# A change to a kernel

A Trainium2 kernel in Tile. Each change is traced through the code before it is run; then its result is given, and at the end why.

## The inputs

From the reference program:

~~~python
kernel_name = 'mk_gnn_preln_d1_gnn_r8_884bc8'
~~~

The reference program's inputs, by name, type and shape:

~~~text
x: float32 [12500, 128]
src: int32 [400000]
dst: int32 [400000]
edge_attr_32: float32 [400000, 32]
edge_weight1: float32 [400000, 1]
node_vec1: float32 [12500, 1]
L0_gnn_w_src: float32 [128, 128]
L0_gnn_b_src: float32 [128]
L0_gnn_w_dst: float32 [128, 128]
L0_gnn_fc_w1: float32 [32, 64]
L0_gnn_fc_b1: float32 [64]
L0_gnn_fc_w2: float32 [64, 64]
L0_gnn_fc_b2: float32 [64]
L0_gnn_fc_w3: float32 [64, 128]
L0_gnn_fc_b3: float32 [128]
L0_gnn_w_sep: float32 [128, 256]
L0_gnn_b_sep: float32 [256]
L0_gnn_alpha_dot: float32 [1, 8, 16]
L0_gnn_w_proj: float32 [128, 128]
L0_gnn_b_proj: float32 [128]
~~~

## The kernel

This version passes the check below. Parts that the changes do not touch are left out, as marked.

~~~python
from contextlib import ExitStack
import numpy as np
import concourse.bass as bass
import concourse.tile as tile
from concourse import mybir
from concourse.bass import ds
from concourse.masks import make_identity
from concourse._compat import with_exitstack
F32 = mybir.dt.float32
BF16 = mybir.dt.bfloat16
F32R = mybir.dt.float32r
I32 = mybir.dt.int32
# ... lines 13 to 15 left out
PSUM = bass.MemoryType.PSUM
DRAM = bass.MemoryType.DRAM
P = 128
C = 128
H = 8
RAD = 32
BANK = 512
FC = 64
ROW = C + H
RESTART = -(2.0**126)
SKIP = 2.0**20
LN_EPS = 1e-5
RP = 125
TPI = 125
SORT_T = 25
CH = 4
GRP = 16
T = 128
TS = 4
SEC = T * TS
W = 64
PR = 2 * SEC
MP = 8
MQ = 2 * MP
LAG = 12
RAW = 4
AHEAD = 13
# ... lines 43 to 48 stand in the diff
    x, src, dst = a["x"], a["src"], a["dst"]
    ea, ew = a["edge_attr_32"], a["edge_weight1"]
    N, E = x.shape[0], src.shape[0]
    NB = -(-N // P)
    NT = E // P
    RC = E // RP
    NS = -(-E // SEC)
    NP = NS // 2
# ... lines 57 to 59 left out
    dram = ctx.enter_context(tc.tile_pool(name="dram", bufs=1, space=DRAM))
    const = ctx.enter_context(tc.tile_pool(name="const", bufs=1))
    t_src = dram.tile([N, C], F32, name="t_src")
    t_dst = dram.tile([N + W, C], F32, name="t_dst")
    agg = dram.tile([N + W, ROW], F32, name="agg")
    xb = dram.tile([N, C], F32, name="xb")
# ... lines 66 to 72 stand in the diff
    src_s = dram.tile([E, 1], I32, name="src_s")
    ew_s = dram.tile([E, 1], F32, name="ew_s")
# ... lines 75 to 81 stand in the diff
    XG = 14
    groups = [(t, min(t + XG, NF)) for t in range(0, NF, XG)]
    x_v = x[0:NF * P, :].rearrange("(p t) c -> p t c", t=NF)
# ... lines 85 to 91 left out
    ident = const.tile([P, P], F32, name="ident")
# ... lines 93 to 107 left out
    part8 = const.tile([P, 1], F32, name="part8")
    nc.vector.tensor_scalar(part8, part, float(H), None, op0=ALU.mult)
    spread = const.tile([MQ, P], BF16, name="spread")
    below = const.tile([MQ, P], F32, name="below")
    nc.vector.tensor_scalar(below, lane[:MQ, :], part8[:MQ], None, op0=ALU.subtract)
# ... lines 113 to 118 stand in the diff
    def zero(i, z):
        av = agg[0:N, :].rearrange("(p t) c -> p (t c)", p=RP)
        nc.sync.dma_start(out=av[:, i * zc * ROW:(i + 1) * zc * ROW], in_=z)
        if i == 0:
            nc.sync.dma_start(out=agg[N:N + W, :], in_=z[:W, 0:ROW])
    NZ = N // RP // zc
    def mark():
        with tc.tile_pool(name="mark", bufs=1) as mp:
# ... lines 127 to 146 left out
    with tc.tile_pool(name="node", bufs=2) as np_, tc.tile_pool(name="node1", bufs=1) as n1, \
            tc.tile_pool(name="node_ps", bufs=2, space=PSUM) as nps, tc.manual_schedule():
# ... lines 149 to 165 left out
        CC = E // P
# ... lines 167 to 172 left out
        eb = n1.tile([P, NS, 2], I32, name="eb")
# ... lines 174 to 177 left out
        b_n, dot, heads, w1, b1, w2, b2, w3, b3, w_a, b_a, w_v, w_proj, b_out, b_v = wt.values()
        def load_targets():
            nc.sync.dma_start(out=cur[:, 1:CC + 1], in_=dst.rearrange("(p c) -> p c", p=P))
            at = dst[CC - 1:CC]
            with nc.allow_non_contiguous_dma(reason="single targets"):
# ... lines 183 to 191 left out
                nc.sync.dma_start(out=ends[h:NH, 16, :], in_=bass.AP(
                    at.tensor, at.offset, [[1, 1], [E - 1 - (NS - 1) * SEC, 2]]))
                at = dst[SEC:SEC + 1]
                nc.sync.dma_start(out=nexts[0:h], in_=bass.AP(at.tensor, at.offset, [[17 * SEC, h], [SEC, 17]]))
                at = dst[(h * 17 + 1) * SEC:(h * 17 + 1) * SEC + 1]
# ... lines 197 to 203 stand in the diff
        EARLY = (-(-2 * NS // P) - 2) * (P // 2)
        def load_limits():
            with nc.allow_non_contiguous_dma(reason="single targets"):
                at = dst[done(U0) * SEC:done(U0) * SEC + 1]
                nc.sync.dma_start(out=lim[:, 0:UNITS], in_=bass.AP(at.tensor, at.offset, [[1, 1], [8 * SEC, UNITS]]))
# ... lines 209 to 214 stand in the diff
                ap = a[name]
                if name == "b_src":
# ... lines 217 to 259 left out
            pt = nps.tile([P, 4, P], F32, name="pt")
# ... lines 261 to 321 left out
            pt = nps.tile([P, 4, P], F32, name="pt")
# ... lines 323 to 333 left out
        def falls(j):
            s0, s1 = j * CC // 4, (j + 1) * CC // 4
            nc.vector.tensor_tensor(gt[:, s0:s1], cur[:, s0:s1], cur[:, s0 + 1:s1 + 1], op=ALU.is_gt)
        def fits():
# ... lines 338 to 346 left out
            for o in range(0, CC, BANK):
                w = min(BANK, CC - o)
                nc.tensor.matmul(tot[:, :w], ones_b, gt[:, o:o + w], start=(o == 0), stop=False,
                                 skip_group_check=True)
# ... lines 351 to 363 stand in the diff
            nc.vector.tensor_copy(bad, sum_)
            nc.sync.dma_start(out=ends_d[:, 1:2 * NS + 1].rearrange("o (p c) -> (o p) c", p=NH),
                              in_=ends.rearrange("p s i -> p (s i)"))
            none = n1.tile([1, 2], I32, name="none")
# ... lines 368 to 377 left out
        NE = 2 * NS
        NC = -(-NE // P)
# ... lines 380 to 388 left out
        def places():
            on = n1.tile([NC, P], F32, name="on")
            nc.vector.tensor_tensor(on, to[:, 0, :], to[:, 1, :], op=ALU.is_equal)
            nc.vector.scalar_tensor_tensor(on, on, SKIP, to[:, 0, :], op0=ALU.mult, op1=ALU.add)
            pt = nps.tile([P, NC], F32, name="pb", bufs=1)
# ... lines 394 to 400 stand in the diff
        bare = const.tile([P, ROW], F32, name="bare")
        nc.vector.memset(bare, 0.0)
        bvb = n1.tile([C, P], F32, name="bvb")
        def spans():
            nc.vector.tensor_sub(far, eb[:, :, 1], eb[:, :, 0])
            for f in range(2):
                q = slice(f * W, (f + 1) * W)
# ... lines 408 to 416 stand in the diff
            nc.vector.tensor_add(b_out, pv[:, 0, :], b_out)
            nc.tensor.transpose(pv[:, 1, :], bvb, ident)
# ... lines 419 to 425 stand in the diff
        past = n1.tile([1, NX + 1 - E], BF16, name="past")
        def marks(j):
            s_ = slice(j * CC // 4, (j + 1) * CC // 4)
# ... lines 429 to 445 left out
        for i in range(Q):
# ... lines 447 to 472 left out
                raw_scales(i // 4 - 2, i // 4 - 1)
            if i == 19:
# ... lines 475 to 480 stand in the diff
            q = i - (Q - 10)
            products(i, 1)
# ... lines 483 to 490 left out
    def edges(src_r, ew_r, ea_t, key):
        dst_r = dstp[1:E + 1, :].rearrange("(t p) o -> t (p o)", p=P)
        nxt_r = dstp[2:E + 2, :].rearrange("(t p) o -> t (p o)", p=P)
        group = f"scatter_{key}"
        with tc.tile_pool(name=f"idx_{key}", bufs=1) as ip, \
                tc.tile_pool(name=f"ld_{key}", bufs=3) as lp, \
                tc.tile_pool(name=f"gt_{key}", bufs=4) as gp, \
                tc.tile_pool(name=f"sb_{key}", bufs=2) as sp, \
# ... lines 499 to 531 left out
                gs = gp.tile([P, CH, C], F32, name="gs")
# ... lines 533 to 673 left out
    def sort():
# ... lines 675 to 678 left out
        T = SORT_T
        with tc.tile_pool(name="so1", bufs=1) as k1, tc.tile_pool(name="so2", bufs=2) as k2, \
                tc.tile_pool(name="so_ps", bufs=1, space=PSUM) as kp:
# ... lines 682 to 689 left out
            above = k1.tile([P, P], F32, name="above")
# ... lines 691 to 737 left out
            with tc.For_i(0, NT // T, 1, name="place") as it:
# ... lines 739 to 743 left out
                for t in range(T):
                    lo, hi = digits(cols, t)
                    lp = kp.tile([P, P], F32, name="lp")
# ... lines 747 to 751 left out
                    at = k2.tile([P, NB], F32, name="at")
# ... lines 753 to 768 left out
                    for table, row, q in ((ea_s, e_t[:, t, :], 0), (ew_s, cols[:, 4, t:t + 1], 0),
                                          (src_s, ids[:, 1, t:t + 1], 0), (dstp, ids[:, 0, t:t + 1], 1)):
                        nc.gpsimd.indirect_dma_start(
                            out=table[:, :], in_=row, in_offset=None,
                            out_offset=bass.IndirectOffsetOnAxis(ap=pos[:, q:q + 1], axis=0))
    def windows():
# ... lines 775 to 779 left out
        with tc.tile_pool(name="ps", bufs=1, space=PSUM) as pp, \
                tc.manual_schedule(), ExitStack() as held, ExitStack() as work:
            lp = held.enter_context(tc.tile_pool(name="ld", bufs=2, side="right"))
            sp = work.enter_context(tc.tile_pool(name="wk2", bufs=2))
            bank = pp.tile([P, BANK], F32, name="misc")
# ... lines 785 to 792 stand in the diff
                ns = -(-n // TS)
                ri = lp.tile([P, 2, P], I32, name="ri")
                rb = lp.tile([P, 1], I32, name="rb")
# ... lines 796 to 811 left out
                rel[u] = sp.tile([P, T], F32, name="rel")
# ... lines 813 to 837 left out
                w_g[k] = lp.tile([P, PR], F32, name="w_b", bufs=3)
# ... lines 839 to 846 left out
            def split_md(k, i):
                if i == 0:
                    m3[k] = lp.tile([P, 2, C], F32R, name="m3")
                    nc.scalar.copy(m3[k][:, 0, :], md[k])
                else:
                    nc.vector.tensor_sub(m3[k][:, 1, :], md.pop(k), m3[k][:, 0, :])
            def gather(k, f):
# ... lines 854 to 860 stand in the diff
                for t in range(tiles(k, f)):
                    nc.gpsimd.indirect_dma_start(
                        out=gs[:, t, :], out_offset=None, in_=t_src[:, :],
                        in_offset=bass.IndirectOffsetOnAxis(ap=idx[:, t0 + t:t0 + t + 1], axis=0))
                gath[k, f] = gs
            def e_T(k):
                eTs[k] = sp.tile([P, 2 * T], F32, name="eT")
                nc.vector.transpose(eTs[k], e_g.pop(k))
            def mlp1(k):
                p1 = [pp.tile([P, 2 * T], F32, name="m1"), half[:, 0:2 * T]]
# ... lines 871 to 873 left out
                h1s[k] = sp.tile([P, 2, 2 * T], F32, name="h1")
# ... lines 875 to 877 left out
                p2 = pp.tile([P, 2, BANK], F32, name="p3")
# ... lines 879 to 889 left out
                ohT[k] = sp.tile([P, SEC], F32R, name="ohT")
# ... lines 891 to 893 left out
                p3s[k] = pp.tile([C, 2, BANK], F32, name="p3")
# ... lines 895 to 928 left out
            def alphas(k, f):
                pa = pp.tile([C, SEC], F32, name="pa")
# ... lines 931 to 934 left out
                return pa[:, 0:n], sl[:, 0:n]
            def alphas_sum(k, f, pa, sl):
                al = sp.tile([C, SEC], F32, name="al", bufs=6)[:, 0:tiles(k, f) * T]
                nc.vector.scalar_tensor_tensor(al, pa, 0.25, sl, op0=ALU.mult, op1=ALU.add)
# ... lines 939 to 964 stand in the diff
                    S_all[m] = sp.tile([P, SEC], F32, name="S")
                    at = sc_d[m % 2][0]
                    at = bass.AP(at.tensor, at.offset, [[32 * SEC, MQ], [SEC, H], [1, SEC]])
                    nc.sync.dma_start(out=S_all[m], in_=at)
            def load_sm(m):
                sms[m] = sp.tile([MQ, SEC + 1], BF16, name="sm")
                at = same[0:1, m * MQ * SEC:m * MQ * SEC + 1]
# ... lines 972 to 978 stand in the diff
                nc.vector.tensor_tensor_scan(Ms[m][:, 0, :], spread_marks(m, 0), S_all[m], RESTART,
                                             op0=ALU.add, op1=ALU.max)
            def softmax_down(m):
                M = Ms[m]
                nc.vector.tensor_tensor_scan(M[:, 1, ::-1], spread_marks(m, 1)[:, ::-1], M[:, 0, ::-1], RESTART,
                                             op0=ALU.add, op1=ALU.max)
            def softmax_exp(m):
                Ps[m] = sp.tile([P, SEC], F32, name="Pr", bufs=1)
                nc.scalar.activation(Ps[m], Ms[m][:, 0, :], AF.Exp)
            def softmax_sub(m):
# ... lines 989 to 1001 stand in the diff
                t0 = i * (TS // 2)
                for t in range(TS // 2):
                    nc.tensor.transpose(pt[:, t, :], Ps[m][:, (t0 + t) * T:(t0 + t + 1) * T], ident)
# ... lines 1005 to 1015 stand in the diff
                t0 = c % 16 * 8
                nc.vector.tensor_tensor(
                    ohs[c][:, :, 0:W - 1], lane[:T, 0:W - 1].unsqueeze(1).to_broadcast([T, 8, W - 1]),
                    loc[:, t0:t0 + 8].unsqueeze(2).to_broadcast([T, 8, W - 1]), op=ALU.is_equal)
# ... lines 1020 to 1023 left out
            def values(c, f):
                V = pp.tile([T, TS, C], F32, name="V") if c < NP - LAG else \
                    pp.tile([T, TS, C], F32, name=f"pm{f}")
                n = tiles(c, f)
# ... lines 1028 to 1034 stand in the diff
                    Pem[c // MP][:, 0:n, q, :].unsqueeze(3).to_broadcast([T, n, H, C // H]))
            def sums(c):
                acc = half[:, 0:ROW]
                for t in range(TS):
# ... lines 1039 to 1046 left out
                accs[c] = ob
            def store_win(c):
                nc.sync.dma_start(out=win[c * P:(c + 1) * P, :], in_=accs[c])
# ... lines 1050 to 1073 stand in the diff
                nc.vector.tensor_mul(q, q, r[:n].unsqueeze(3).to_broadcast([n, 4, H, C // H]))
            def unit_turn(u, pool, bank):
                n, g = unit_rows(u)[2], gu.pop(u)
# ... lines 1077 to 1083 stand in the diff
                py = pp.tile([P, 4, C], F32, name=bank)
                for t in range(4):
                    nc.tensor.matmul(py[:n, t, :], qT[:, t, :n], w_proj, start=True, stop=True)
                pys[u] = py
            def unit_out(u):
                n0, n1, n = unit_rows(u)
                y = xs.pop(u)
                nc.vector.tensor_add(y[:n], pys.pop(u)[:n], y[:n])
                nc.sync.dma_start(out=out[n0:n1, :].rearrange("(p t) c -> p t c", t=4), in_=y[:n])
            LAST_M = (NP - 1) // MP
# ... lines 1094 to 1097 left out
            def width(g):
                return min(P, NE - g * P)
# ... lines 1100 to 1103 left out
                nodes[g] = sp.tile([P, P + 2], I32, name="node", bufs=2)
                nc.sync.dma_start(out=nodes[g][:, 0:w + 2], in_=ends_d[0:1, e0:e0 + w + 2].to_broadcast([P, w + 2]))
            def block_load(g):
                w, e0 = width(g), g * P
                if g not in nodes:
                    block_nodes(g)
# ... lines 1110 to 1116 stand in the diff
                rrs[g] = sp.tile([P, ROW], F32, name="rr", bufs=1)
                for i in range(2):
                    nc.sync.dma_start(out=rrs[g][i * q:(i + 1) * q, :], in_=rows_w[s:s + q, i * (W - 1), :])
            def block_maxima(g):
                w, node = width(g), nodes.pop(g)
# ... lines 1122 to 1132 left out
            def block_factors(g):
                w, up, mx = width(g), ups[g], mxs[g][:, 0:width(g)]
                de = des[g] = sp.tile([P, P], F32, name="de", bufs=2)[:, 0:w]
                nc.vector.tensor_add(de, up[:, 0:w], cuts.pop(g)[:, 0:w])
                nc.vector.tensor_sub(de, de, up[:, 1:1 + w])
                nc.vector.tensor_sub(mx, mx, up[:, 1:1 + w])
            def block_exp(g):
                nc.scalar.activation(des[g], des[g], AF.Exp)
                mx = mxs[g][:, 0:width(g)]
                nc.scalar.activation(mx, mx, AF.Exp)
            def block_columns(g):
                w, rr = width(g), rrs.pop(g)
                rx = sp.tile([P, C], F32, name="rx", bufs=1)
                nc.scalar.copy(rx[:w].rearrange("p (h k) -> p h k", h=H),
                               rr[:w, C:ROW].unsqueeze(2).to_broadcast([w, H, C // H]))
                pt = small()
                nc.tensor.transpose(pt[:, 0, 0:w], rr[:w, 0:C], ident[:w, :w])
                nc.tensor.transpose(pt[:, 1, 0:w], rx[:w, :], ident[:w, :w])
                mx = mxs.pop(g)
                nc.vector.tensor_mul(mx[:, 1:w:2], mx[:, 1:w:2], differ.pop(g)[:, 1:w:2])
                tots[g] = [sp.tile([P, P], F32, name=n, bufs=2) for n in ("rn", "rd")]
                for k, r in enumerate(tots[g]):
                    nc.vector.tensor_mul(r[:, 0:w].rearrange("p (s i) -> p i s", i=2),
                                         pt[:, k, 0:w].rearrange("p (i s) -> p i s", i=2),
                                         mx[:, 0:w].rearrange("p (s i) -> p i s", i=2))
            def block_totals(g):
                w, de = width(g), des.pop(g)
                for k, r in enumerate(tots[g]):
                    nc.vector.tensor_tensor_scan(r[:, 0:w], de, r[:, 0:w],
                                                 tots[g - 1][k][:, P - 1:P] if g else 0.0, op0=ALU.mult, op1=ALU.add)
            def block_quotients(g):
                w = width(g)
                qe[g] = sp.tile([P, P], F32, name="qe", bufs=1)
                q = qe[g][:, 0:w]
                nc.vector.tensor_scalar(q, tots[g][1][:, 0:w], 1e-16, None, op0=ALU.add)
                nc.vector.reciprocal(q, q)
                nc.vector.tensor_mul(q, q, tots[g][0][:, 0:w])
            def block_rows_out(g, ob):
                w = width(g)
                po = small().rearrange("p k q -> p (k q)")
                nc.tensor.matmul(po[:w, 0:C], qe.pop(g)[:, 0:w], w_proj, start=True, stop=True)
                nc.vector.tensor_add(ob[:w, :], po[:w, 0:C], b_out[:w])
            def block_out(g):
                ob = sp.tile([P, C], F32, name="obk", bufs=1)
                block_rows_out(g, ob)
                nc.sync.dma_start(out=obs_d[g * P:(g + 1) * P, :], in_=ob)
# ... lines 1179 to 1185 stand in the diff
                tc.add_to_no_dep_group("combined", st.ins)
# ... lines 1187 to 1198 stand in the diff
            def has(k):
                return 0 <= k < NP
# ... lines 1201 to 1204 left out
                load_w(k)
            def step(k):
# ... lines 1207 to 1213 stand in the diff
                    prep_load(0)
                if has(k + 2) and k >= 0:
                    load_w(k + 2)
                if has(k + 4) and k + 4 >= 2:
                    load_md(k + 4)
                if k % 2 and k >= -1 and has(k + 3):
# ... lines 1220 to 1226 stand in the diff
                if k == 4:
                    prep_make(0)
                if k % 16 == 7 and has(k + 9):
# ... lines 1230 to 1247 left out
                if has(k):
                    sources(k, 0)
                if has(k + 2):
# ... lines 1251 to 1256 stand in the diff
                    alphas_sum(k - 1, 0, *sl)
                if has(k + 2):
# ... lines 1259 to 1273 left out
                if has(c - 1):
                    sums(c - 1)
                    if k >= NP:
                        if k == NP + LAG:
# ... lines 1278 to 1285 stand in the diff
                    scores(k - 2)
                if k == NP:
# ... lines 1288 to 1303 left out
                if has(k - 1) and k < NP:
                    alphas_sum(k - 1, 1, *sl)
                if k == NP:
                    nc.scalar.activation(warm, eps[0:1, :], AF.Exp)
# ... lines 1308 to 1313 stand in the diff
                    softmax_T(m - 1, 0)
                if has(k + 1):
                    mlp2(k + 1)
                if has(k - MP):
# ... lines 1318 to 1324 left out
            last = NC - 1
            for k in range(-5, NP):
                step(k)
                if k == NP - 4:
                    block_load(last - 1)
                if k == NP - 2:
                    block_maxima(last - 1)
# ... lines 1332 to 1348 stand in the diff
                for i in range(2):
                    nc.sync.dma_start(out=rrs[last][i * q:(i + 1) * q - 2, :],
                                      in_=rows_w[s:s + q - 2, i * (W - 1), :])
            def last_rows_2():
                q = width(last) // 2
                for i in range(2):
# ... lines 1355 to 1371 stand in the diff
            for k in range(NP, NP + LAG + 1):
# ... lines 1373 to 1393 stand in the diff
    def load_xb(x_fin):
        for t0, t1 in groups:
# ... lines 1396 to 1399 left out
    def final(fp, x_fin, turned, product):
        ends_q = [1, 3] + list(range(6, Q, 3)) + [Q]
        parts = [(quads[a][0], quads[b - 1][1]) for a, b in zip([0] + ends_q, ends_q)]
        at = [next(j for j, (t0, t1) in enumerate(parts) if t0 <= q0 < t1) for q0, _ in quads]
        gs, qTs = {}, {}
        def load_g(j):
            t0, t1 = parts[j]
            gs[j] = fp.tile([P, t1 - t0, ROW], F32, name=f"g{j}", bufs=1)
# ... lines 1408 to 1430 left out
            qTs[i] = fp.tile([P, 4, P], F32, name="qT")
# ... lines 1432 to 1445 left out
        made = 0
# ... lines 1447 to 1457 left out
    with fit.Else():
        with tc.tile_pool(name="none", bufs=1) as op:
# ... lines 1460 to 1468 left out
        with tc.tile_pool(name="bias", bufs=1) as op:
            bias = op.tile([RP, C], F32, name="bias")
# ... lines 1471 to 1484 left out
        with tc.tile_pool(name="fin_b", bufs=3) as fp, tc.tile_pool(name="fin1_b", bufs=1) as f1, \
                tc.tile_pool(name="fin_ps", bufs=2, space=PSUM) as fps, tc.manual_schedule():
# ... lines 1487 to 1489 left out
            final(fp, x_fin, lambda i: fps.tile([P, 4, P], F32, name="pt"),
                  lambda i: fps.tile([P, 4, C], F32, name="py"))
# ... lines 1492 to 1522 left out
~~~

## The check

Each version is built for the chip and then run in the instruction-level simulator with its race detector on. The run must end, and the outputs must be finite and agree with the reference within bounds. A version can fail by a data race, a semaphore race, a deadlock, NaN or inf, wrong values, a read of memory that it has not written, or a refusal by the build. The simulator fills memory that was never written with NaN and refuses most reads of bytes that still belong to an earlier tile. Tile gives a tile its slot at its first write; tiles of one tag take their slots in the order in which the code first writes them, while other ready work may be reordered; a deadlock over slots is found when the kernel is built.

## Change 1, to the kernel above

~~~diff
--- before.py
+++ after.py
@@ -43,6 +43,8 @@
 UNIT = 512
 UNITS = 23
 U0 = 306
+DIRECT = 13
+GSB = 5
 @with_exitstack
 def gnn_kernel(ctx: ExitStack, tc: tile.TileContext, a: dict, out: bass.AP):
     nc = tc.nc
@@ -66,7 +68,8 @@
     win = dram.tile([NS * W, ROW], F32, name="win")
     obs_d = dram.tile([2 * NS, C], F32, name="obs_d")
     ends_d = dram.tile([1, 2 * NS + 2], I32, name="ends_d")
-    max_d = dram.tile([H, 2 * NS], F32, name="max_d")
+    MW = 2 * MQ * -(-NP // MP)
+    max_d = dram.tile([H, MW], F32, name="max_d")
     sc_d = [dram.tile([MP // 2, P, SEC], F32, name=f"sc_d{i}") for i in range(2)]
     dstp = dram.tile([E + 2, 1], I32, name="dstp")
     same = dram.tile([1, NX + 1], BF16, name="same")
@@ -75,7 +78,9 @@
     ea_s = dram.tile([E, RAD], F32, name="ea_s")
     def done(k):
         return 2 * (k - LAG - 2) + 2
-    assert done(U0 + 4 * (UNITS - 1)) < NS and UNITS * UNIT + P * 4 >= N - UNIT
+    D = NP - DIRECT
+    IN_AGG = done(U0 + 4 * (UNITS - 1)) // 2
+    assert D < IN_AGG and done(U0 + 4 * (UNITS - 1)) < NS and UNITS * UNIT + P * 4 >= N - UNIT
     NF = N // P
     tail = N - NF * P
     assert NB == NF + 1
@@ -113,6 +118,9 @@
     above = const.tile([MQ, P], F32, name="above")
     nc.vector.tensor_scalar(above, below, 0.0, None, op0=ALU.is_ge)
     nc.vector.scalar_tensor_tensor(spread, below, float(H), above, op0=ALU.is_lt, op1=ALU.mult)
+    spread4 = const.tile([MQ, P], BF16, name="spread4")
+    nc.vector.tensor_copy(spread4.rearrange("i (j b h) -> i j b h", j=4, b=4),
+                          spread.rearrange("i (b j h) -> i j b h", b=4, j=4))
     zc = 5
     assert N % RP == 0 and N // RP % zc == 0
     base = const.tile([1, 2, NP], I32, name="base")
@@ -197,7 +205,7 @@
                 nc.sync.dma_start(out=nexts[h:NH, 0:16], in_=bass.AP(at.tensor, at.offset, [[1, 1], [SEC, 16]]))
         nexts = n1.tile([NH, 17], I32, name="nexts")
         nc.vector.memset(nexts, 0)
-        lim = n1.tile([1, UNITS + 2], I32, name="lim")
+        lim = n1.tile([1, UNITS + 3], I32, name="lim")
         thr = n1.tile([1, UNITS], F32, name="thr")
         nc.gpsimd.iota(thr, pattern=[[UNIT, UNITS]], base=UNIT, channel_multiplier=0,
                        allow_small_or_imprecise_dtypes=True)
@@ -209,6 +217,7 @@
                 nc.sync.dma_start(out=lim[:, UNITS:UNITS + 1], in_=dst[EARLY * SEC:EARLY * SEC + 1].unsqueeze(0))
                 nc.sync.dma_start(out=lim[:, UNITS + 1:UNITS + 2],
                                   in_=dst[(NS - 1) * SEC:(NS - 1) * SEC + 1].unsqueeze(0))
+                nc.sync.dma_start(out=lim[:, UNITS + 2:UNITS + 3], in_=dst[2 * D * SEC:2 * D * SEC + 1].unsqueeze(0))
         def weights_list():
             pairs = []
             for name, t in wt.items():
@@ -351,13 +360,15 @@
             nc.tensor.matmul(tot[:, 0:1], cnt, ones[:, 0:1], start=False, stop=True, skip_group_check=True)
             sum_ = n1.tile([1, 1], F32, name="sum_")
             nc.vector.tensor_reduce(sum_, tot, AX.X, ALU.add)
-            miss = n1.tile([1, UNITS + 3], F32, name="miss")
+            miss = n1.tile([1, UNITS + 4], F32, name="miss")
             nc.vector.tensor_tensor(miss[:, 0:UNITS], lim[:, 0:UNITS], thr, op=ALU.is_lt)
             nc.vector.tensor_scalar(miss[:, UNITS:UNITS + 1], lim[:, UNITS:UNITS + 1], float(UNITS * UNIT), None,
                                     op0=ALU.is_ge)
             nc.vector.tensor_scalar(miss[:, UNITS + 1:UNITS + 2], lim[:, UNITS + 1:UNITS + 2], float(N - W + 1), None,
                                     op0=ALU.is_lt)
             nc.vector.tensor_copy(miss[:, UNITS + 2:UNITS + 3], ends[0:1, 0, 0:1])
+            nc.vector.tensor_scalar(miss[:, UNITS + 3:UNITS + 4], lim[:, UNITS + 2:UNITS + 3], float(UNITS * UNIT),
+                                    None, op0=ALU.is_gt)
             more_ = n1.tile([1, 1], F32, name="more_")
             nc.vector.tensor_reduce(more_, miss, AX.X, ALU.add)
             nc.vector.tensor_add(sum_, sum_, more_)
@@ -394,7 +405,10 @@
             nc.tensor.transpose(pt, on, ident[:NC, :NC])
             nc.vector.tensor_copy(ids, pt)
         w_score = const.tile([C, C], F32, name="w_score")
-        w_s = const.tile([C, 32], F32, name="w_s")
+        w_s4 = const.tile([C, 4, 32], F32, name="w_s4")
+        w_s = w_s4[:, 0, :]
+        w_all = n1.tile([C, 32], F32, name="w_all")
+        ids_d = const.tile([P, DIRECT], I32, name="ids_d")
         b_s = const.tile([P, 1], F32, name="b_s")
         tgt = const.tile([P, NP], F32, name="tgt")
         far = const.tile([P, NS], BF16, name="far")
@@ -408,9 +422,27 @@
                 nc.vector.tensor_scalar(tgt[q, :], eb[q, f::2, 0], part[q, :], float(f * W),
                                         op0=ALU.add, op1=ALU.subtract)
             nc.vector.tensor_scalar(w_score, heads, dot, 0.8, op0=ALU.mult, op1=ALU.mult)
-            nc.vector.memset(w_s, 0.0)
-            nc.vector.tensor_copy(w_s[:, 0:H], w_score[:, 0:C:C // H])
+            nc.vector.memset(w_s4, 0.0)
+            for b in range(4):
+                nc.vector.tensor_copy(w_s4[:, b, b * H:(b + 1) * H], w_score[:, 0:C:C // H])
+                nc.vector.tensor_copy(w_all[:, b * H:(b + 1) * H], w_score[:, 0:C:C // H])
             nc.vector.tensor_copy(bvb, b_v.to_broadcast([C, P]))
+        def direct_ids():
+            nodes_d = n1.tile([P, 3, DIRECT], F32, name="nodes_d")
+            hide = n1.tile([P, DIRECT], F32, name="hide")
+            nc.vector.memset(nodes_d, SKIP)
+            for f in range(2):
+                q = slice(f * W, (f + 1) * W)
+                for e, s0, i in ((0, 2 * D + f, 0), (1, 2 * D + f, 1), (2, 2 * D + f + 1, 0)):
+                    n = len(range(s0, NS, 2))
+                    nc.vector.tensor_copy(nodes_d[q, e, 0:n], eb[q, s0::2, i])
+            t = tgt[:, D:NP]
+            nc.vector.tensor_tensor(hide, t, nodes_d[:, 2, :], op=ALU.is_ge)
+            for e in range(2):
+                nc.vector.tensor_tensor(nodes_d[:, e, :], t, nodes_d[:, e, :], op=ALU.is_equal)
+                nc.vector.tensor_add(hide, hide, nodes_d[:, e, :])
+            nc.vector.scalar_tensor_tensor(hide, hide, SKIP, t, op0=ALU.mult, op1=ALU.add)
+            nc.vector.tensor_copy(ids_d, hide)
         def cuts():
             pv = nps.tile([P, 4, P], F32, name="pt")
             nc.tensor.matmul(pv[:, 0, :], bvb, w_proj, start=True, stop=True)
@@ -419,7 +451,7 @@
             nc.vector.tensor_scalar(bare[:, 0:C], pv[:, 1, :], -1e-16, None, op0=ALU.mult)
             pb = nps.tile([P, 1], F32, name="pb", bufs=1)
             for j in range(4):
-                nc.tensor.matmul(pb[32 * j:32 * j + 32, :], w_s, b_a, start=True, stop=True)
+                nc.tensor.matmul(pb[32 * j:32 * j + 32, :], w_all, b_a, start=True, stop=True)
             nc.vector.tensor_scalar(b_s, pb, 0.25, None, op0=ALU.mult)
             places()
         sm = n1.tile([P, CC], BF16, name="sm")
@@ -475,6 +507,8 @@
                 spans()
             if i == 21:
                 cuts()
+            if i == 22:
+                direct_ids()
         for t in range(Q, 4 * RQ):
             raw_gather(t)
         for i in range(Q - 10, Q):
@@ -785,8 +819,9 @@
             warm = sp.tile([1, 1], F32, name="warm", bufs=1)
             half = bank[:, 0:BANK // 2]
             prep, d_g, w_g, md, gath = {}, {}, {}, {}, {}
-            eTs, h1s, h2s, ohT, m3, mTs, als, S_all, sms, Ps, Pem, pvx, ohs, accs, xs, Ms, pms, p3s, rads, rel, locs, made, gu, qTs, pys = (
-                {} for _ in range(25))
+            dqs, eTs, h1s, h2s, ohT, m3, mTs, als, S_all, sms, Ps, Pem, pvx, ohs, accs, xs, Ms, pms, p3s, rads, rel, locs, made, gu, qTs, pys = (
+                {} for _ in range(26))
+            ready, late_out = [], []
             def prep_load(u):
                 t0 = u * P
                 n = min(P, NT - t0)
@@ -854,7 +889,7 @@
                 if k < RAW:
                     return
                 gs = early[k][:, f * SEC:(f + 1) * SEC].rearrange("p (t c) -> p t c", c=C) if k < AHEAD else \
-                    lp.tile([P, TS, C], F32, name=f"gs{f}", bufs=5)
+                    lp.tile([P, TS, C], F32, name=f"gs{f}", bufs=GSB)
                 u = k // 16
                 idx = prep[u]
                 t0 = (k % 16 * 2 + f) * TS
@@ -939,26 +974,26 @@
                 als[2 * k + f] = al
             def scores(k):
                 ps = pp.tile([P, SEC], F32, name="m1")
+                m, b = k // MP, k % MP // 2
                 js = range(4 if has(k) else 2)
                 ns = [tiles(k - 1 + j // 2, j % 2) * T for j in js]
                 for j in js:
-                    nc.tensor.matmul(ps[32 * j:32 * j + 32, 0:ns[j]], w_s, als.pop(2 * k - 2 + j),
-                                     start=True, stop=True)
-                Sp = sp.tile([P, SEC], F32, name="Sp")
-                m, b = k // MP, k % MP // 2
+                    nc.tensor.matmul(ps[32 * j:32 * j + 32, 0:ns[j]], w_s4[:, b if m == LAST_M else 0, :],
+                                     als.pop(2 * k - 2 + j), start=True, stop=True)
                 if m == LAST_M:
                     if b == 0:
                         S_all[m] = sp.tile([P, SEC], F32, name="S")
-                        nc.vector.memset(S_all[m], 0.0)
-                    for j0 in range(0, len(ns), 2):
-                        for n0, n1, j1 in ((0, ns[j0 + 1], j0 + 2), (ns[j0 + 1], ns[j0], j0 + 1)):
-                            if n0 < n1:
-                                q = slice(32 * j0, 32 * j1)
-                                nc.scalar.activation(Sp[q, n0:n1], ps[q, n0:n1], AF.Identity, bias=b_s[q], scale=1.0)
+                        nc.scalar.activation(S_all[m], ps, AF.Identity, bias=b_s, scale=1.0)
+                        return
+                    S = S_all[m]
+                    if min(ns) == SEC:
+                        nc.vector.tensor_add(S, ps, S)
+                        return
                     for j in js:
-                        q = 32 * b + H * j
-                        nc.scalar.dma_start(out=S_all[m][q:q + H, 0:ns[j]], in_=Sp[32 * j:32 * j + H, 0:ns[j]])
+                        q = slice(32 * j, 32 * j + 32)
+                        nc.vector.tensor_add(S[q, 0:ns[j]], ps[q, 0:ns[j]], S[q, 0:ns[j]])
                     return
+                Sp = sp.tile([P, SEC], F32, name="Sp", bufs=1)
                 nc.scalar.activation(Sp, ps, AF.Identity, bias=b_s, scale=1.0)
                 nc.sync.dma_start(out=sc_d[m % 2][b], in_=Sp)
                 if b == MP // 2 - 1:
@@ -972,7 +1007,7 @@
                 nc.sync.dma_start(out=sms[m], in_=bass.AP(at.tensor, at.offset, [[SEC, MQ], [1, SEC + 1]]))
             def spread_marks(m, o):
                 pt = pp.tile([P, SEC], F32, name="m1")
-                nc.tensor.matmul(pt, spread, sms[m][:, o:o + SEC], start=True, stop=True)
+                nc.tensor.matmul(pt, spread4 if m == LAST_M else spread, sms[m][:, o:o + SEC], start=True, stop=True)
                 return pt
             def softmax_up(m):
                 Ms[m] = sp.tile([P, 2, SEC], F32, name="M", bufs=1)
@@ -989,13 +1024,27 @@
                 M = Ms[m]
                 nc.vector.tensor_sub(M[:, 0, :], S_all[m], M[:, 1, :])
                 with nc.allow_non_contiguous_dma(reason="the maxima at the sections' ends"):
-                    n = min(MQ, NS - m * MQ)
-                    whole = MQ if n == MQ else n - 1
-                    for e, q0, q1, o in ((0, 0, n, 0), (1, 0, whole, SEC - 1),
-                                         (1, whole, n, E - 1 - (NS - 1) * SEC)):
+                    if m == LAST_M:
+                        at = max_d[0:1, 0:1]
+                        n = NS - m * MQ - 1
+                        j, b = n % 4, n // 4
+                        assert b == 3
+                        both = sp.tile([P, 2], F32, name="both", bufs=1)
+                        nc.vector.tensor_copy(both, M[:, 1, 0:SEC:SEC - 1])
+                        q = 32 * j + b * H
+                        ends_m = [(i, 0, 4 - (i == j), 2, both[32 * i:32 * i + (4 - (i == j)) * H, :]) for i in range(4)]
+                        ends_m += [(j, b, b + 1, 1, both[q:q + H, 0:1])]
+                        for j0, b0, b1, w, ap in ends_m:
+                            nc.sync.dma_start(out=bass.AP(at.tensor, at.offset + (m * MQ + 4 * b0 + j0) * 2,
+                                                          [[8, b1 - b0], [MW, H], [1, w]]), in_=ap)
+                        o = E - 1 - (NS - 1) * SEC
+                        nc.sync.dma_start(out=bass.AP(at.tensor, at.offset + (m * MQ + 4 * b + j) * 2 + 1,
+                                                      [[MW, H], [1, 1]]), in_=M[q:q + H, 1, o:o + 1])
+                        return
+                    for e, q0, q1, o in ((0, 0, MQ, 0), (1, 0, MQ, SEC - 1)):
                         if q1 > q0:
                             at = max_d[0:1, (m * MQ + q0) * 2 + e:(m * MQ + q0) * 2 + e + 1]
-                            at = bass.AP(at.tensor, at.offset, [[2, q1 - q0], [2 * NS, H], [1, 1]])
+                            at = bass.AP(at.tensor, at.offset, [[2, q1 - q0], [MW, H], [1, 1]])
                             nc.sync.dma_start(out=at, in_=M[q0 * H:q1 * H, 1, o:o + 1])
             def softmax_T(m, i):
                 pt = half[:T, :].rearrange("p (t q) -> p t q", t=TS // 2)
@@ -1005,11 +1054,13 @@
                 if i == 0:
                     Pem[m] = sp.tile([T, TS, MQ, H], F32, name="Pem")
                 nc.scalar.copy(Pem[m][:, t0:t0 + TS // 2].rearrange("p t q h -> p t (q h)"), pt)
+            def place_of(c, f):
+                q = c % MP * 2 + f
+                return q if c // MP < LAST_M else 4 * (q % 4) + q // 4
             def weights(c):
                 pvx[c] = sp.tile([T, 2, TS, ROW], F32, name="pvx")
-                q = c % MP * 2
                 for f in range(2):
-                    nc.scalar.copy(pvx[c][:, f, :, C:ROW], Pem[c // MP][:, :, q + f, :])
+                    nc.scalar.copy(pvx[c][:, f, :, C:ROW], Pem[c // MP][:, :, place_of(c, f), :])
             def one_hot(c):
                 loc = locs[c // 16]
                 ohs[c] = sp.tile([T, 8, W], F32, name="oh", bufs=2)
@@ -1028,7 +1079,7 @@
                 for t in range(n):
                     o = f * SEC + t * T
                     nc.tensor.matmul(V[:, t, :], mTs[c][:, o:o + T], w_v, start=True, stop=True)
-                q = c % MP * 2 + f
+                q = place_of(c, f)
                 nc.vector.tensor_mul(
                     pvx[c][:, f, 0:n, 0:C].rearrange("p t (h k) -> p t h k", h=H),
                     V[:, 0:n, :].rearrange("p t (h k) -> p t h k", h=H),
@@ -1050,24 +1101,55 @@
             def store(c, f):
                 at = nc.sync.value_load(base[0:1, f, c:c + 1])
                 nc.sync.dma_start(out=agg[ds(at, W - 1), :], in_=accs[c][f * W:(f + 1) * W - 1, :])
+            def direct_quotients(c):
+                o = accs[c]
+                rd = sp.tile([P, H], F32, name="dr")
+                nc.vector.tensor_scalar(rd, o[:, C:ROW], 1e-16, None, op0=ALU.add)
+                nc.vector.reciprocal(rd, rd)
+                dqs[c] = sp.tile([P, C], F32, name="dq")
+                nc.vector.tensor_mul(dqs[c].rearrange("p (h k) -> p h k", h=H),
+                                     o[:, 0:C].rearrange("p (h k) -> p h k", h=H),
+                                     rd.unsqueeze(2).to_broadcast([P, H, C // H]))
+            def direct_turn(c):
+                pys[c] = pp.tile([P, 2, BANK], F32, name="p3")
+                nc.tensor.transpose(pys[c][:, 0, 0:P], dqs.pop(c), ident)
+                qTs[c] = sp.tile([P, C], F32, name="dT")
+                nc.scalar.copy(qTs[c], pys[c][:, 0, 0:P])
+            def direct_out(c):
+                py = pys.pop(c)[:, 1, 0:C]
+                nc.tensor.matmul(py, qTs.pop(c), w_proj, start=True, stop=True)
+                y = xw_at(c)
+                nc.vector.tensor_add(y, py, y)
+                ready.append(c)
+                if late_out:
+                    direct_scatter()
+            def direct_scatter():
+                for c in ready:
+                    st = nc.gpsimd.indirect_dma_start(
+                        out=out[:, :], in_=xw_at(c), in_offset=None,
+                        out_offset=bass.IndirectOffsetOnAxis(ap=ids_d[:, c - D:c - D + 1], axis=0),
+                        bounds_check=N - 1, oob_is_err=False)
+                    tc.declare_no_dep(st.ins, group="combined", reason="each node's row is written once")
+                    tc.add_to_no_dep_group("combined", st.ins)
+                ready.clear()
             def unit_rows(u):
                 n0, n1 = u * UNIT, min((u + 1) * UNIT, N)
                 assert (n1 - n0) % 4 == 0
                 return n0, n1, (n1 - n0) // 4
             def load_unit(u, pool):
                 n0, n1, n = unit_rows(u)
-                gu[u] = pool.tile([P, 4, ROW], F32, name="gu", bufs=1 if u < UNITS else 2)
-                (nc.gpsimd if u == UNITS - 1 else nc.sync).dma_start(out=gu[u][:n], in_=agg[n0:n1, :].rearrange("(p t) c -> p t c", t=4))
+                gu[u] = pool.tile([P, 4, ROW], F32, name="gu", bufs=1)
+                nc.sync.dma_start(out=gu[u][:n], in_=agg[n0:n1, :].rearrange("(p t) c -> p t c", t=4))
             def load_x(u, pool):
                 n0, n1, n = unit_rows(u)
-                xs[u] = pool.tile([P, 4, C], F32, name="xs", bufs=1 if u < UNITS else 2)
-                (nc.gpsimd if u >= UNITS - 1 else nc.sync).dma_start(out=xs[u][:n], in_=x[n0:n1, :].rearrange("(p t) c -> p t c", t=4))
+                xs[u] = pool.tile([P, 4, C], F32, name="xs", bufs=1)
+                (nc.scalar if u == UNITS - 1 else nc.sync).dma_start(out=xs[u][:n], in_=x[n0:n1, :].rearrange("(p t) c -> p t c", t=4))
             def unit_bias(u):
                 n = unit_rows(u)[2]
                 nc.vector.tensor_add(xs[u][:n], xs[u][:n], b_out[:n].unsqueeze(1).to_broadcast([n, 4, C]))
             def unit_quotients(u, pool):
                 n, g = unit_rows(u)[2], gu[u]
-                r = pool.tile([P, 4, H], F32, name="ru", bufs=1 if u < UNITS else 2)
+                r = pool.tile([P, 4, H], F32, name="ru", bufs=1)
                 nc.vector.tensor_scalar(r[:n], g[:n, :, C:ROW], 1e-16, None, op0=ALU.add)
                 nc.vector.reciprocal(r[:n], r[:n])
                 q = g[:n, :, 0:C].rearrange("p t (h k) -> p t h k", h=H)
@@ -1077,7 +1159,7 @@
                 pt = pp.tile([P, 4, P], F32, name=bank)
                 for t in range(4):
                     nc.tensor.transpose(pt[:, t, :n], g[:n, t, 0:C], ident[:n, :n])
-                qTs[u] = pool.tile([P, 4, P], F32, name="qT", bufs=1 if u < UNITS else 2)
+                qTs[u] = pool.tile([P, 4, P], F32, name="qT", bufs=1)
                 nc.scalar.copy(qTs[u][:, :, :n], pt[:, :, :n])
             def unit_product(u, bank):
                 n, qT = unit_rows(u)[2], qTs.pop(u)
@@ -1110,7 +1192,7 @@
                 mxs[g] = sp.tile([P, P], F32, name="mx", bufs=2)
                 at = max_d[0:1, e0:e0 + 1]
                 nc.sync.dma_start(out=mxs[g][:, 0:w], in_=bass.AP(
-                    at.tensor, at.offset, [[NE, H], [0, C // H], [1, w]]))
+                    at.tensor, at.offset, [[MW, H], [0, C // H], [1, w]]))
             def block_rows(g):
                 q = width(g) // 2
                 s = g * (P // 2)
@@ -1179,7 +1261,7 @@
             def scatter(g):
                 w = width(g)
                 st = nc.gpsimd.indirect_dma_start(
-                    out=out[:, :], in_=ye[:w, g, :], in_offset=None,
+                    out=out[:, :], in_=ye_at(g)[:w, :], in_offset=None,
                     out_offset=bass.IndirectOffsetOnAxis(ap=ids[:w, g:g + 1], axis=0),
                     bounds_check=N - 1, oob_is_err=False)
                 tc.declare_no_dep(st.ins, group="combined", reason="each node's row is written once")
@@ -1187,12 +1269,21 @@
             def rows_x(g):
                 w = width(g)
                 nc.gpsimd.indirect_dma_start(
-                    out=xe[:w, g, :], out_offset=None, in_=x[:, :],
+                    out=xe_at(g)[:w, :], out_offset=None, in_=x[:, :],
                     in_offset=bass.IndirectOffsetOnAxis(ap=ids[:w, g:g + 1], axis=0),
                     bounds_check=N - 1, oob_is_err=False)
-            def add_rows(g0, g1):
-                w = width(g1 - 1)
-                nc.vector.tensor_add(ye[:w, g0:g1, :], ye[:w, g0:g1, :], xe[:w, g0:g1, :])
+            def rows_dx(c):
+                nc.gpsimd.indirect_dma_start(
+                    out=xw_at(c), out_offset=None, in_=x[:, :],
+                    in_offset=bass.IndirectOffsetOnAxis(ap=ids_d[:, c - D:c - D + 1], axis=0),
+                    bounds_check=N - 1, oob_is_err=False)
+            big = {}
+            def xw_at(c):
+                return big["xw", (c - D) // TS][:, (c - D) % TS, :]
+            def xe_at(g):
+                return big["xe", g // TS][:, g % TS, :]
+            def ye_at(g):
+                return big["ye", g // 8][:, g % 8 * C:(g % 8 + 1) * C]
             stages = {0: lambda g: (block_load(g), block_rows(g)), 2: block_maxima, 4: block_factors,
                       6: block_columns, 7: block_totals, 8: block_quotients, 9: block_out}
             assert LAST_M * MP == (NC - 1) * SB and NP - LAST_M * MP < MP and LATE + (NC - 3) * SB + 9 < NP and (LATE + 5) % MP == 3
@@ -1207,7 +1298,8 @@
                 c = k - LAG
                 if has(c - 2) and k <= NP:
                     store_win(c - 2)
-                    store(c - 2, 0)
+                    if c - 2 < IN_AGG:
+                        store(c - 2, 0)
                 if k % 16 == 4 and has(k + 12):
                     prep_load((k + 12) // 16)
                 if k == 2:
@@ -1220,7 +1312,7 @@
                     load_d((k + 3) // 2)
                 if has(k) and k % MP == 4:
                     load_sm(k // MP)
-                if has(c - 2) and k <= NP:
+                if has(c - 2) and k <= NP and c - 2 < IN_AGG:
                     store(c - 2, 1)
                 if k % 16 == 8 and has(k + 8):
                     prep_turn((k + 8) // 16)
@@ -1251,6 +1343,8 @@
                     gather(k + 2, 0)
                 if unit and q == 2:
                     unit_turn(u, sp, "m1")
+                if c - 2 >= D and has(c - 2):
+                    direct_turn(c - 2)
                 if has(k + 1):
                     split_md(k + 1, 1)
                 if has(k - 1):
@@ -1278,8 +1372,11 @@
                             last_rows_2()
                         else:
                             store_win(c - 1)
-                        store(c - 1, 0)
-                        store(c - 1, 1)
+                        if c - 1 < IN_AGG:
+                            store(c - 1, 0)
+                            store(c - 1, 1)
+                    if c - 1 >= D:
+                        direct_quotients(c - 1)
                 if has(c):
                     one_hot(c)
                 if 0 <= k - 2 < NP - 1 and k % 2 == 1:
@@ -1308,6 +1405,11 @@
                 if unit and q == 2:
                     unit_product(u, "m1")
                     unit_out(u)
+                    if u == UNITS - 1:
+                        late_out.append(u)
+                        direct_scatter()
+                if c - 2 >= D and has(c - 2):
+                    direct_out(c - 2)
                 if has(k):
                     message(k)
                 if has(k - MP) and r == 3:
@@ -1332,17 +1434,30 @@
                     block_nodes(last)
                 if k == NP - 1:
                     block_factors(last - 1)
-            held.close()
-            tail_pool = held.enter_context(tc.tile_pool(name="fin1", bufs=1, side="right"))
-            ye = tail_pool.tile([P, NC, C], F32, name="ye")
-            xe = tail_pool.tile([P, NC, C], F32, name="xe")
-            rest = range(UNITS, -(-N // UNIT))
-            nc.gpsimd.dma_start(out=ye[:, 0:last - 1, :],
-                                in_=obs_d[0:(last - 1) * P, :].rearrange("(g p) c -> p g c", p=P))
-            for u in rest:
-                load_x(u, tail_pool)
+            for i in range(-(-DIRECT // TS)):
+                big["xw", i] = lp.tile([P, TS, C], F32, name="gs0", bufs=GSB)
+            for i in range(-(-NC // TS)):
+                big["xe", i] = lp.tile([P, TS, C], F32, name="gs1", bufs=GSB)
+            for i in range(2):
+                big["ye", i] = lp.tile([P, PR], F32, name="w_b", bufs=3)
+            for c in range(D, NP):
+                rows_dx(c)
+            g0 = min(8, last - 1)
+            nc.gpsimd.dma_start(out=big["ye", 0][:, 0:g0 * C].rearrange("p (g c) -> p g c", c=C),
+                                in_=obs_d[0:g0 * P, :].rearrange("(g p) c -> p g c", p=P))
+            nc.gpsimd.dma_start(out=big["ye", 1][:, 0:(last - 1 - g0) * C].rearrange("p (g c) -> p g c", c=C),
+                                in_=obs_d[g0 * P:(last - 1) * P, :].rearrange("(g p) c -> p g c", p=P))
+            for i in range(-(-DIRECT // TS)):
+                n = min(TS, DIRECT - i * TS)
+                nc.gpsimd.tensor_tensor(big["xw", i][:, 0:n, :], big["xw", i][:, 0:n, :],
+                                        b_out.unsqueeze(1).to_broadcast([P, n, C]), op=ALU.add)
             for g in range(NC):
                 rows_x(g)
+            def sum_rows():
+                for g in range(0, last - 1, TS):
+                    n = min(TS, last - 1 - g)
+                    v = big["ye", g // 8][:, g % 8 * C:(g % 8 + n) * C].rearrange("p (g c) -> p g c", c=C)
+                    nc.gpsimd.tensor_tensor(v, v, big["xe", g // TS][:, 0:n, :], op=ALU.add)
             def last_rows():
                 q, s = width(last) // 2, last * (P // 2)
                 rrs[last] = sp.tile([P, ROW], F32, name="rr", bufs=1)
@@ -1355,17 +1470,18 @@
                     nc.scalar.dma_start(out=rrs[last][(i + 1) * q - 2:(i + 1) * q, :],
                                       in_=accs[NP - 1][i * (W - 1):i * (W - 1) + W + 1:W, :])
             def rows_end(g):
-                block_rows_out(g, ye[:, g, :])
-                add_rows(g, g + 1)
+                w, y = width(g), ye_at(g)
+                block_rows_out(g, y)
+                nc.vector.tensor_add(y[:w, :], y[:w, :], xe_at(g)[:w, :])
             jobs = {
                 3: lambda: block_exp(last - 1),
                 4: lambda: block_load(last),
                 6: lambda: (block_maxima(last), block_rows(last - 1)),
-                7: lambda: (block_columns(last - 1), block_factors(last)),
-                8: lambda: (block_totals(last - 1), block_quotients(last - 1), block_exp(last),
-                            add_rows(0, last - 1), [scatter(g) for g in range(last - 1)]),
-                9: lambda: rows_end(last - 1),
-                10: lambda: [unit_bias(u) for u in rest],
+                7: lambda: (sum_rows(), [scatter(g) for g in range(last - 1)]),
+                8: lambda: (block_factors(last), block_exp(last)),
+                9: lambda: block_columns(last - 1),
+                10: lambda: (block_totals(last - 1), block_quotients(last - 1)),
+                LAG: lambda: (rows_end(last - 1), scatter(last - 1)),
                 LAG - 1: last_rows,
             }
             assert SB * (NC - 1) + LAG + 1 == NP + 6
@@ -1373,21 +1489,13 @@
                 step(k)
                 if k - NP in jobs:
                     jobs[k - NP]()
-            for u in rest:
-                load_unit(u, tail_pool)
+            direct_turn(NP - 1)
+            direct_out(NP - 1)
             block_columns(last)
-            for u in rest:
-                unit_quotients(u, tail_pool)
-            for u, t in zip(rest, ("pm0", "pm1")):
-                unit_turn(u, tail_pool, t)
             block_totals(last)
             block_quotients(last)
-            for u, t in zip(rest, ("V", "pa")):
-                unit_product(u, t)
-                unit_out(u)
             rows_end(last)
-            for g in range(last - 1, NC):
-                scatter(g)
+            scatter(last)
             work.close()
     out_v = out[0:NF * P, :].rearrange("(p t) c -> p t c", t=NF)
     agg_v = agg[0:NF * P, :].rearrange("(p t) c -> p t c", t=NF)
~~~

### Trace

1. Hunks in order.
- DIRECT=13 and GSB=5 are added.
- `max_d` gets row pitch MW; D and IN_AGG are added with an assert.
- `spread4` is added; `lim` and `miss` each get one more column.
- `w_s4`, `w_all` and `ids_d` appear; `direct_ids` runs at i == 22.
- `scores` for LAST_M accumulates in SBUF; `spread_marks`, `softmax_sub`, `weights` and `values` follow a new row order.
- `direct_quotients`, `direct_turn` (PSUM tag "p3"), `direct_out` and `direct_scatter` are added.
- Unit loads change queues; the two tail units go.
- `ye`, `xe` and the new `xw` move into slots of tags "w_b", "gs1" and "gs0".
- The jobs are reordered.

2. Sizes. `NT = E // P`, the divisor RP=125 and the asserts fit E=400000: NS=782, NP=391, LAST_M=48, NC=13, SB=32. Then `SB * (NC - 1) + LAG + 1` = 397 = NP+6. N is a multiple of 625 and at most 12800, so 12500 fits. D=378 and IN_AGG=done(394)//2=381, so the assert holds. The last section, 781, has 128 edges, one tile.

3. Score rows. `w_s4[:, b, b*H:(b+1)*H]` places the heads at 32j+8b. `scores` is called with 385, 387, 389 and 391, giving b=0..3. At b=0 the four ns are 512, so ps is full and S = ps + b_s on all 128 partitions. At b=1 and 2 the other 24 columns of the weight are zero by the memset, so the add changes only its own rows. At b=3, js has two entries and ns=[512,128]; `min(ns)` is 128, so the loop adds only 32j..32j+32 up to ns[j], exactly what matmul wrote. One PSUM input per VectorE instruction is legal. Does b_s hold every row? `w_all` repeats the heads four times in 32 columns, so yes. Unused sections 14 and 15 hold the finite bias.

4. Does the scan use the same order? `spread` columns are (b j h) with section 4b+j; `spread4` is written as (j b h). Partition 32j+8b+h then takes section 4b+j, matching step 3. After the transpose the place is 4j+b, and `place_of` gives 4*(q%4)+q//4. `weights` and `values` both use it, so the permutation is consistent.

5. Maxima. n=13, so j=1 and b=3, and the assert passes. `0:SEC:SEC-1` selects columns 0 and 511. For i=0: sections 0,4,8,12; i=1: 1,5,9; i=2: 2,6,10,14; i=3: 3,7,11,15. Do 14 and 15 go out of bounds? They land at columns 1564..1567; MW=2*16*49=1568, so they fit the padding. Section 13 takes q=56, column 1562 from `both`, and 1563 from M[56:64,1,127]. The destination [b,h,w] order equals partitions 8b+h. Reader `block_load` uses [MW,H], and its last column is 1563. Every column read is written.

6. Ids. e=0 and e=1 have 13 entries in each half; e=2 has 13 for f=0 and 12 for f=1, and the last stays SKIP. A row is hidden if its target reaches the next section's first node, or equals the section's first or last node. Those end nodes belong to the blocks. Past the last section, a target above N-1 is dropped by `bounds_check=N - 1`; the `N - W + 1` test makes that window reach N. 3·2^20+t is exact in fp32. `tgt` comes from `spans`, called before i == 22. Each remaining id is unique, so the "combined" group skips no real conflict among scatters.

7. Are nodes left uncovered between unit 22 (rows below 11776) and window 378? `is_gt` on dst[2*D*SEC] counts a miss when that node exceeds 11776, and a miss selects the fallback under `fit.Else()`. With uniform degrees the node would be near 12096, and the fallback would run. With a thin tail the direct path runs. Either way the coverage is complete. Empty interior nodes depend on `bare` being added in the left-out lines of `sums`; that line is not visible.

8. Overlap of unit 22 with direct rows: unit_out(22) should fall at k=396, and `ready` holds scatters until `late_out.append(u)`. Scatters then follow in program order, and the unit's write is not in the "combined" group, so Tile keeps the dependence. Unit 22's rows need windows through 380. Those are stored by the k=393 call under `c - 1 < IN_AGG`.

9. Slots. After step 390, xw takes four "gs0" tiles of five slots, succeeding pairs 386..389; `sources` ran for them. xe takes four "gs1". ye takes two "w_b" of three; since `load_w(k + 2)` in step k already reuses the slot of k-1, the slots are free. ye[0] holds g 0..7 (1024 columns = PR), ye[1] g 8..12. First direct_out is at k=392, after the xw gathers and bias add were issued, so no slot cycle appears.

10. Could xw rows with dropped ids be read unwritten? The gpsimd add reads all 128 rows, though hidden ids skip theirs. Earlier `xe` did the same with `ids` carrying SKIP, over bytes of the closed "ld" pool. How the simulator marks skipped rows is not printed. Here the bytes underneath are gathered finite floats, and such rows are dropped again at the scatter by the same ids. This stays the residual risk.

11. PSUM. `direct_turn` takes "p3" at k≥392, when no pair k+1 remains for `mlp2`. The transpose uses bank 0 and the product bank 1, each with its own start. Keys of `pys` and `qTs` (0..22 against 378..390) do not clash. dqs(c-1) is made one step before its turn; 390 is closed by the two calls after the loop. GpSimd touches only SBUF operands.

12. Jobs. rr (one buffer): block_rows(11) at 6, popped at 9, last_rows at 11. qe (one buffer): written at 10, read at 12, then g=12. mx and de have two buffers for g=11 and 12. sum_rows and scatter at 7 (k=398) follow unit_out at 396. Totals(11) precede totals(12). Nothing is consumed before it is made.

13. Space. sp gains about 2.1 KB (dq, dT, dr, both) and loses 2 KB through Sp bufs=1; const gains about 0.7 KB; the tail pool goes. The total cannot be formed, but growth is small.

14. Weighing: no fault closes with certainty. The riskiest access is the full-row read of xw after a gather with skipped ids; the scatter's `bounds_check=N - 1` with the same `ids_d` keeps those rows out of the output. A pass is forecast.

Verdict before the run: it passes the check (chance of passing: 74 in 100).

### Result

The version passed the check. It also gave the right result on a Trainium2 chip.

## Why change 1 passed

A near version deadlocked:

~~~text
DeadlockException: Deadlock detected!
Tile m1_54359 (needed by I-54360, InstMatmult from kernel.py::1168) is waiting for a slot of tag 'm1' (without tag= or offset=, a tile's tag is its name) of pool 'ps' (bufs=1); all of that tag's slots are held by m1_54324.
If the tiles on a line above must be live at the same time, raise bufs= for their tag or give some of them another tag.
  line 1628, in kernel: with tile.TileContext(nc) as tc:
~~~

From that version to this one (the hunks that bear on the fault; one other is left out):

~~~diff
--- before.py
+++ after.py
@@ -1112,10 +1112,10 @@
                                      rd.unsqueeze(2).to_broadcast([P, H, C // H]))
             def direct_turn(c):
-                pys[c] = pp.tile([P, SEC], F32, name="m1")
-                nc.tensor.transpose(pys[c][:, 0:P], dqs.pop(c), ident)
+                pys[c] = pp.tile([P, 2, BANK], F32, name="p3")
+                nc.tensor.transpose(pys[c][:, 0, 0:P], dqs.pop(c), ident)
                 qTs[c] = sp.tile([P, C], F32, name="dT")
-                nc.scalar.copy(qTs[c], pys[c][:, 0:P])
+                nc.scalar.copy(qTs[c], pys[c][:, 0, 0:P])
             def direct_out(c):
-                py = pys.pop(c)[:, P:2 * P]
+                py = pys.pop(c)[:, 1, 0:C]
                 nc.tensor.matmul(py, qTs.pop(c), w_proj, start=True, stop=True)
                 y = xw_at(c)
~~~

The easiest break is PSUM slots. `direct_turn` allocates a tile that stays live until `direct_out` writes and reads its second half. Between the two calls `step` runs `unit_product(u, "m1")`, which allocates its own `py = pp.tile([P, 4, C], F32, name=bank)`.

In the near version `direct_turn` also took tag "m1". Counting from the hunk header `+1159,7`, the message's line 1168 is the matmul in `unit_product`. The holder, m1_54324, is `direct_turn`'s tile, the one that the repair moves off "m1": its release needs `direct_out`, which the manual order places after that matmul. With bufs=1 neither proceeds. The likely first meeting is k=392, with unit 21 and pair 378; the lines defining `unit` and `q` are left out.

The passing line is `pys[c] = pp.tile([P, 2, BANK], F32, name="p3")`. The printed `mlp2(k + 1)` is guarded by `has(k + 1)`, which is false from k=390 on, so nothing printed claims "p3" between turn and out; each `direct_out` precedes the next turn. `unit_turn` may keep "m1", because its product takes a fresh tile after the copy has read the old one.

The deciding rule, from the message: a tile waits while its tag's slots are all held. The build stopped, so the near version never reached a chip; this version gave the right result on one.

The trace in hindsight. Step 11 decided it: "takes "p3" at k≥392, when no pair k+1 remains", with the two calls after the loop closing pair 390. It did not name the "m1" claim by `unit_product` between turn and out, the alternative that fails. Steps 3 (the call with 391), 7 (`bare`) and 8 (unit timing at 396) rested partly on left-out lines. The build settles step 13's unformed space total. The pass settles step 10's doubt about rows skipped by the gather only if the run took the direct path and not the fallback of step 7, which the printed inputs do not show.

To carry over. When a new stage keeps a PSUM tile of a single-slot tag from one call to a later one under a manual schedule, list every allocation of that tag issued between the two calls, and choose a tag whose other users have finished.
